# A change to a kernel

A Trainium2 kernel in raw Bass. Each change is traced through the code before it is run; then its result is given, and at the end why.

## The inputs

From the reference program:

~~~python
kernel_name = 'mk_conv_attn_hybrid_d2_conv_nhwc256_r2_506969'
~~~

The reference program's inputs, by name, type and shape:

~~~text
x: float32 [8, 32, 25, 128]
L0_conv_W_in: float32 [512, 128]
L0_conv_conv_w: float32 [256, 4]
L0_conv_conv_b: float32 [256]
L0_conv_W_xproj: float32 [48, 256]
L0_conv_W_dt: float32 [256, 16]
L0_conv_b_dt: float32 [256]
L0_conv_A_log: float32 [256, 16]
L0_conv_D_skip: float32 [256]
L0_conv_W_out: float32 [128, 256]
L0_conv_ln_w: float32 [128]
L1_attn_W: float32 [128, 384]
L1_attn_proj_w: float32 [128, 128]
L1_attn_proj_b: float32 [128]
L1_ffn_Wr: float32 [128, 8]
L1_ffn_br: float32 [8]
L1_ffn_W1: float32 [8, 128, 256]
L1_ffn_b1: float32 [8, 256]
L1_ffn_W2: float32 [8, 256, 128]
L1_ffn_b2: float32 [8, 128]
L1_ffn_gamma: float32 [128]
L1_ffn_beta: float32 [128]
~~~

## The kernel

This version passes the check below. Parts that the changes do not touch are left out, as marked.

~~~python
import concourse.bass as bass
from concourse import mybir
from contextlib import ExitStack
class Signal:
    def __init__(self, sem, per_turn, primed=0):
        self.sem = sem
        self.per_turn = per_turn
        self.primed = primed
    def at(self, turn, k):
        return turn * self.per_turn + k + self.primed
class Order:
    def __init__(self, sem, per_turn):
        self.sem = sem
        self.per_turn = per_turn
        self.count = 0
    def after(self, engine, turn, ins):
        self.count += 1
        ins.then_inc(self.sem, 1)
        engine.wait_ge(self.sem, turn * self.per_turn + self.count)
def mamba_attention_moe(nc, x, w_in_t, conv_w, conv_b, w_xp_t, w_dt_t, b_dt, a_log, d_skip, w_out_t,
# ... lines 21 to 27 left out
    B, T, J, C = x.shape
    TOK = T * J
    P = 128
# ... lines 31 to 36 left out
    H = 8
    HD = C // H
    NE, _, F = w1.shape
    FC = F // P
    TOPK = 2
    TT = 100
    NT = TOK // TT
    HALF = TOK // 2
    ST = [(k * P, min(P, TOK - k * P)) for k in range((TOK + P - 1) // P)]
    NST = len(ST)
    BANK = 512
# ... lines 48 to 50 left out
    Q_PARTS = [0, 0, 1, 1, 0, 2]
    K_PARTS = [0, 1, 0, 1, 2, 0]
    KST = len(Q_PARTS) * HD
# ... lines 54 to 56 left out
    out_v = out.rearrange("n t j c -> n (t j) c").rearrange("n (k p) c -> n p k c", p=TT)
    ctx = ExitStack()
    with ctx:
        def sb(name, shape, dt=f32):
            return ctx.enter_context(nc.sbuf_tensor(name, shape, dt))
        def sem(name):
            return ctx.enter_context(nc.semaphore(name))
        def sig(name, per_turn=1):
            return Signal(sem(name), per_turn)
        freed = []
        def freeing(name, per_turn=1):
            freed.append(Signal(sem(name), per_turn, primed=1))
            return freed[-1]
# ... lines 70 to 82 left out
        w_r_sb = sb("w_r_sb", [P, NE])
        b_r_sb = sb("b_r_sb", [1, NE])
# ... lines 85 to 90 stand in the diff
        pick_c = sb("pick_c", [C_ROWS, NS, P], bf16)
        x_mean = sb("x_mean", [P, B])
        def by_chunk(name):
            return sb(name, [P, NC_, TOK])
        x_tok = sb("x_tok", [TT, NT, C])
# ... lines 96 to 101 left out
        xnT = sb("xnT", [P, TOK])
        conv_acc, z_act, xc, dt_sb, sp_e, sp_l = map(by_chunk, ("conv_acc", "z_act", "xc", "dt_sb", "sp_e", "sp_l"))
# ... lines 104 to 110 stand in the diff
        hst = sb("hst", [P, 2, TOK])
        g = sb("g", [P, 2, TOK])
        x_sum = sb("x_sum", [TT, NT, C])
        rms_v = sb("rms_v", [TT, 3, NT])
        def over(tile, size, rows=P, **dims):
            spec = " ".join(dims)
            return tile[0:rows, :, :].rearrange("p a b -> p (a b)")[:, 0:size].rearrange(f"p ({spec}) -> p {spec}", **dims)
        sq = over(sp_e, NT * C, rows=TT, k=NT, c=C)
        o_rms = over(z_act, NT * C, rows=TT, k=NT, c=C)
        def norm_tiles(name):
            return {k: sb(f"{name}_{k}", [TT, a, NT]) if k != "stats" else sb(f"{name}_{k}", [TT, NT, a])
                    for k, a in (("stats", 6), ("mv", 3), ("r", 2))}
# ... lines 123 to 142 stand in the diff
        oT = part_rest
        o_tok_v = o_tok[:, :, :, :].rearrange("p h i d -> p h (i d)")
# ... lines 145 to 157 stand in the diff
        top_w = sb("top_w", [B, 4])
        w_diag = sb("w_diag", [B, B, TOPK])
        w_all = sb("w_all", [P, B * TOPK])
        idx = sb("idx", [1, B * TOPK], u32)
        PS = ctx.enter_context(nc.psum_tensor("PS", [P, 8 * BANK], f32))
        def bank(b, cols=BANK):
            return PS[:, b * BANK:b * BANK + cols]
        def wide(b):
            return PS[:, b * BANK:b * BANK + TOK]
        def halves(b):
            return PS[:, b * BANK:(b + 2) * BANK].rearrange("p (a t) -> p a t", a=2)[:, :, 0:HALF]
# ... lines 169 to 175 stand in the diff
        fT_dram = nc.dram_tensor("fT_dram", (B, P, TOK), f32).ap()
        top_dram = nc.dram_tensor("top_dram", (B, TOPK), u32).ap()
# ... lines 178 to 203 left out
        sp_ln = sig("sp_ln")
        dt_ready = sig("dt_ready")
# ... lines 206 to 212 stand in the diff
        cb_up = sig("cb_up", NSTEP)
        g_ready = sig("g_ready", NSTEP)
        y_up = sig("y_up", NSTEP)
# ... lines 216 to 232 left out
        NSTK = 2 * len(Q_PARTS)
        stacks_in = sig("stacks_in", 16 * NSTK)
# ... lines 235 to 249 stand in the diff
        oT_up = sig("oT_up")
        oT_ready = sig("oT_ready")
        proj_up = sig("proj_up")
        t2_ready = freeing("t2_ready")
# ... lines 254 to 266 left out
        top_ready = sem("top_ready")
        top_moved = sem("top_moved")
# ... lines 269 to 300 stand in the diff
            return acc, kt, q, 4 * (acc // 2) + q, (acc % 2) * HALF
        NW = [0]
        @block.sync
        def _(sp):
            def load(dst, src):
                NW[0] += 16
                sp.dma_start(dst, src).then_inc(weights_in, 16)
# ... lines 308 to 328 left out
            def turn(n, m):
# ... lines 330 to 340 left out
                if n is not None:
# ... lines 342 to 345 left out
                    sp.dma_start(fT_dram[bass.ds(n, 1)].rearrange("o p f -> (o p) f"), fT[:, :]).then_inc(f_out.sem, 16)
# ... lines 347 to 349 left out
            turn(B - 1, None)
            sp.wait_ge(top_ready, 1)
            sp.dma_start(top_dram, top_i[:, 0:TOPK]).then_inc(top_moved, 16)
            sp.wait_ge(top_moved, 16)
# ... lines 354 to 376 stand in the diff
            nc.gpsimd.memset(w_dt_sb[:, :], 0.0).then_inc(weights_set, 1)
            nc.gpsimd.memset(ones[:, :], 1.0)
            nc.gpsimd.memset(neg_half[:, :], -0.5)
            pool_order.after(pool, 0, nc.gpsimd.memset(ident[:, :], 0.0))
# ... lines 381 to 390 left out
            def rsqrt(out_, in_):
                return nc.gpsimd.tensor_tensor(out_, in_, neg_half[0:in_.shape[0], 0:in_.shape[1]], ALU.pow)
            def turn(n, m):
                if m is not None:
# ... lines 395 to 404 left out
                    rsqrt(rms_v[:, 2, :], rms_v[:, 1, :]).then_inc(rms_ready.sem, 1)
                if n is not None:
                    pool.wait_ge(ln2_var.sem, ln2_var.at(n, 1))
                    rsqrt(norm2["r"][:, 1, :], norm2["r"][:, 0, :]).then_inc(ln2_std.sem, 1)
                if m is not None:
                    pool.wait_ge(ln1_var.sem, ln1_var.at(m, 1))
                    rsqrt(norm1["r"][:, 1, :], norm1["r"][:, 0, :]).then_inc(ln1_std.sem, 1)
            turn(None, 0)
# ... lines 413 to 430 stand in the diff
            act_order.after(act, 0, nc.scalar.activation(a_sb[:, :, :], a_sb[:, :, :], ACT.Exp))
            nc.scalar.mul(a_sb[:, :, :], a_sb[:, :, :], -1.0).then_inc(a_exp, 1)
# ... lines 433 to 437 left out
            def turn(n, m):
# ... lines 439 to 458 left out
                if m is not None:
# ... lines 460 to 473 left out
                    nc.scalar.activation(sp_l[:, :, :], sp_e[:, :, :], ACT.Ln, bias=1.0).then_inc(sp_ln.sem, 1)
                    act.wait_ge(dt_ready.sem, dt_ready.at(m, 1))
                for i in range(NSTEP):
                    if m is not None:
                        ck, s = divmod(i, NS)
                        if i >= 2:
                            act.wait_ge(scan_done.sem, scan_done.at(m, i - 1))
                        nc.scalar.activation(dA[:, i % 2, :].rearrange("p (j t) -> p j t", t=T)[:, :, 1:T],
# ... lines 482 to 499 stand in the diff
                    act.wait_ge(out_up.sem, out_up.at(m, 1))
                    nc.scalar.activation(sq[:, :, :], tokens(2), ACT.Square).then_inc(rms_sq.sem, 1)
                if n is not None:
                    act.wait_ge(oT_up.sem, oT_up.at(n, 1))
                    nc.scalar.copy(oT[:, :].rearrange("p (a t) -> p a t", a=2), halves(4)).then_inc(oT_ready.sem, 1)
                    act.wait_ge(fT_up.sem, fT_up.at(n, 1))
                    act.wait_ge(f_out.sem, f_out.at(n, 0))
                    nc.scalar.copy(fT[:, :].rearrange("p (a t) -> p a t", a=2), halves(4)).then_inc(fT_ready.sem, 1)
                if m is not None:
                    act.wait_ge(ln1T_up.sem, ln1T_up.at(m, 1))
                    nc.scalar.copy(lnT[:, :].rearrange("p (a t) -> p a t", a=2), halves(0)).then_inc(ln1T_ready.sem, 1)
# ... lines 511 to 513 left out
            turn(B - 1, None)
            for i in range(3):
# ... lines 516 to 542 stand in the diff
                dve_order_rt.after(dve, 0, nc.vector.tensor_tensor(
                    pick_c[:, :, :], pick_c[:, :, :],
                    ident[0:C_ROWS, 32 * q:32 * q + NS].unsqueeze(2).to_broadcast([C_ROWS, NS, P]), ALU.add))
            nc.vector.memset(w_diag[:, :, :], 0.0).then_inc(consts_dve, 1)
            dve.wait_ge(weights_in, NW[0])
            def norm_stats(then, tiles, src, eps):
                stats, mv, r = tiles["stats"], tiles["mv"], tiles["r"]
                for k in range(NT):
                    last = nc.vector.bn_stats(stats[:, k, :], src[:, k, :])
                then(last)
                even_m, even_m2, odd_m, odd_m2 = (stats[:, :, c] for c in (1, 2, 4, 5))
                nc.vector.tensor_tensor(mv[:, 0, :], even_m, odd_m, ALU.add)
                nc.vector.tensor_tensor(mv[:, 1, :], even_m, odd_m, ALU.subtract)
                then(nc.vector.tensor_tensor(mv[:, 2, :], even_m2, odd_m2, ALU.add))
                nc.vector.tensor_scalar(mv[:, 0, :], mv[:, 0, :], 0.5, None, ALU.mult)
                nc.vector.scalar_tensor_tensor(mv[:, 1, :], mv[:, 1, :], 0.25, mv[:, 1, :], ALU.mult, ALU.mult)
                then(nc.vector.tensor_scalar(mv[:, 2, :], mv[:, 2, :], 1.0 / C, eps, ALU.mult, ALU.add))
                return nc.vector.tensor_tensor(r[:, 0, :], mv[:, 2, :], mv[:, 1, :], ALU.add)
            def norm_apply(tiles, src, dst):
                for k in range(NT):
                    last = nc.vector.tensor_scalar(dst[:, k, :], src[:, k, :], tiles["mv"][:, 0, k:k + 1],
                                                   tiles["r"][:, 1, k:k + 1], ALU.subtract, ALU.mult)
                return last
            def turn(n, m):
# ... lines 567 to 570 left out
                def athen(ins):
                    dve_order_a.after(dve, n, ins)
# ... lines 573 to 598 left out
                if m is not None:
# ... lines 600 to 602 left out
                    for ck in range(NC_):
# ... lines 604 to 607 left out
                        for back in range(1, TAPS):
                            ins = nc.vector.scalar_tensor_tensor(
# ... lines 610 to 635 left out
                for i in range(NSTEP):
                    if m is not None:
# ... lines 638 to 646 left out
                        nc.vector.tensor_tensor(g[:, i % 2, :], hst[:, i % 2, :], wide(2), ALU.mult).then_inc(g_ready.sem, 1)
                    if n is not None:
                        for j in max_share(i):
                            kt, h = divmod(j, H)
                            rows = ST[kt][1]
# ... lines 652 to 667 stand in the diff
                        dve.wait_ge(y_up.sem, y_up.at(m, i + 1))
                        mthen(nc.vector.scalar_tensor_tensor(xc[:, ck, :], xc[:, ck, :], d_skip_sb[:, ck:ck + 1], wide(0),
                                                             ALU.mult, ALU.add))
                        nc.vector.tensor_tensor(conv_acc[:, ck, :].rearrange("p (t j) -> p j t", j=J),
                                                xc[:, ck, :].rearrange("p (j t) -> p j t", j=J),
# ... lines 673 to 679 stand in the diff
                    mthen(nc.vector.reduce_sum(rms_v[:, 0, :], sq[:, :, :], X))
                    nc.vector.tensor_scalar(rms_v[:, 1, :], rms_v[:, 0, :], 1.0 / C, 1e-6, ALU.mult, ALU.add).then_inc(ms_ready.sem, 1)
                if n is not None:
                    dve.wait_ge(oTok_up.sem, oTok_up.at(n, 1))
                    for b in range(4):
                        src = PS[0:TT, (4 + b) * BANK:(5 + b) * BANK].rearrange("p (k d) -> p k d", d=32)
                        last = nc.vector.reciprocal(o_rec[:, 16 * b:16 * (b + 1)], src[:, :, HD])
                    athen(last)
                    for b in range(4):
                        src = PS[0:TT, (4 + b) * BANK:(5 + b) * BANK].rearrange("p (k d) -> p k d", d=32)
                        rec = o_rec[:, 16 * b:16 * (b + 1)].unsqueeze(2).to_broadcast([TT, 16, HD])
                        last = nc.vector.tensor_tensor(o_tok[:, :, 2 * b:2 * b + 2, :].rearrange("p h i d -> p i h d"),
# ... lines 692 to 754 left out
            for k in range(TOPK):
                last = nc.vector.tensor_scalar(w_diag[:, :, k], ident[0:B, 0:B], top_w[:, 2 + k:3 + k], None, ALU.mult)
            last.then_inc(w_diag_ready, 1)
# ... lines 758 to 785 stand in the diff
            pe.wait_ge(consts_pool, 1)
            pe.wait_ge(consts_dve, 1)
            pe.wait_ge(weights_in, NW[0])
            def channel_major(src, b):
                for k in range(NT):
                    a, o = divmod(k * TT, HALF)
                    last = nc.tensor.transpose(PS[:, (b + a) * BANK + o:(b + a) * BANK + o + TT], src[:, k, :], ident[0:TT, 0:TT])
                return last
            def over_spans(b, lhsT, rhs, start=True, stop=True):
                for at, width in SPANS:
                    last = nc.tensor.matmul(PS[:, b * BANK + at:b * BANK + at + width], lhsT, rhs[:, at:at + width],
                                            start=start, stop=stop)
                return last
            def turn(n, m):
# ... lines 800 to 805 left out
                def max_scores(j):
                    kt, h = divmod(j, H)
                    at, rows = ST[kt]
# ... lines 809 to 811 left out
                    if j >= 2:
                        pe.wait_ge(smax_read.sem, smax_read.at(n, j - 1))
                    b = 4 + 2 * (j % 2)
                    for o, width in SPANS:
# ... lines 816 to 829 stand in the diff
                    if j == 0:
                        pe.wait_ge(max_in.sem, max_in.at(n, 16 * 3))
                    if j >= 2:
                        pe.wait_ge(probs_ready.sem, probs_ready.at(n, j - 1))
                    nc.tensor.matmul(bank(4 + j % 2, HALF)[0:rows], k_stack[:, h, at:at + rows],
                                     q_stack[:, h, q0:q0 + HALF], start=True, stop=True).then_inc(s_up.sem, 1)
                if n is not None:
                    pe.wait_ge(ln1T_ready.sem, ln1T_ready.at(n, 1))
                    pe.wait_ge(mean_read.sem, mean_read.at(n, 0))
                    over_spans(4, w_qkv_sb[:, 0:C], lnT).then_inc(q_up.sem, 1)
                    over_spans(6, w_qkv_sb[:, C:2 * C], lnT).then_inc(k_up.sem, 1)
# ... lines 841 to 854 left out
                if m is not None:
# ... lines 856 to 867 left out
                    for at, width in SPANS:
                        for ck in range(NC_):
                            last = nc.tensor.matmul(PS[:, at:at + width], w_xp_sb[:, ck, :],
# ... lines 871 to 878 left out
                for i in range(NSTEP):
                    if m is not None:
                        if i >= 1:
                            pe.wait_ge(g_ready.sem, g_ready.at(m, i))
                        over_spans(2, pick_c[:, i % NS, :], c_parts).then_inc(cb_up.sem, 1)
                        if i >= 1:
                            sum_states(i - 1)
# ... lines 886 to 904 stand in the diff
                    pe.wait_ge(o_copied.sem, o_copied.at(n, 4))
                    for k in range(NT):
                        for gr in range(2):
                            o = 4 * BANK + k * 2 * P + gr * P
                            last = nc.tensor.transpose(PS[0:TT, o:o + P], o_raw[:, gr, k:TOK:NT], ident[:, :])
                    last.then_inc(oTok_up.sem, 1)
                if m is not None:
                    pe.wait_ge(y_ready.sem, y_ready.at(m, NC_))
                    for k in range(NT):
                        for ck in range(NC_):
                            last = nc.tensor.matmul(PS[0:TT, 2 * BANK + k * C:2 * BANK + (k + 1) * C], conv_acc[:, ck, k * TT:(k + 1) * TT],
                                                    w_out_sb[:, ck, :], start=(ck == 0), stop=(ck == NC_ - 1))
                    last.then_inc(out_up.sem, 1)
                if n is not None:
# ... lines 919 to 928 left out
                    for k in range(NT):
                        last = nc.tensor.matmul(bank(6, 1), f_tok[:, k, :], ones[0:TT, 0:1], start=(k == 0), stop=(k == NT - 1))
# ... lines 931 to 938 left out
            pe.wait_ge(mean_read.sem, mean_read.at(B, 0))
            nc.tensor.matmul(PS[0:B, 0:NE], x_mean[:, :], w_r_sb[:, :], start=True, stop=False)
            nc.tensor.matmul(PS[0:B, 0:NE], ones[0:1, 0:B], b_r_sb[:, :], start=False, stop=True).then_inc(logits_up, 1)
            pe.wait_ge(routed, 1)
            nc.tensor.matmul(PS[0:B, BANK:BANK + NE], ones[0:B, 0:B], rt[:, 3, :], start=True, stop=True).then_inc(loads_up, 1)
            pe.wait_ge(w_diag_ready, 1)
# ... lines 945 to 967 stand in the diff
          'L1_ffn_gamma', 'L1_ffn_beta']
_TRANSPOSED = ('L0_conv_W_in', 'L0_conv_W_xproj', 'L0_conv_W_dt', 'L0_conv_W_out')
_BY_PARTITION = ('L0_conv_conv_b', 'L0_conv_b_dt', 'L0_conv_D_skip', 'L1_ffn_b1')
def kernel(**inputs):
# ... lines 972 to 977 left out
    for name in _NAMES:
# ... lines 979 to 985 left out
        args.append(nc.dram_tensor(f"in_{name}", a.shape, _mybir.dt.from_np(a.dtype), kind="ExternalInput").ap())
# ... lines 987 to 991 left out
~~~

## The check

Each version is built for the chip and then run in the instruction-level simulator with its race detector on. The run must end, and the outputs must be finite and agree with the reference within bounds. A version can fail by a data race, a semaphore race, a deadlock, NaN or inf, wrong values, a read of memory that it has not written, or a refusal by the build. The simulator fills memory that was never written with NaN and refuses most reads of bytes that still belong to an earlier tile. The race detector takes semaphore waits and drains, with what follows from them, as order. Queue order serves between TensorE's matmuls and transposes, except in the row-tile case below; on another engine it does not order a compute instruction's write after an earlier compute instruction's read, whatever the distance. It also counts as data races, when nothing orders them, two engines on one PSUM bank and 32-partition quadrant, reads included; two matmuls from different row tiles of one tiling mode into one bank and quadrant; and two Pool instructions in which different Q7 cores both read or both write the same 16 partitions, the cores being counted from each operand's start partition. A wait on an engine's compute instruction covers its earlier compute instructions. Most reads of SBUF or PSUM bytes last written under another tensor's name are refused, padding included.

## Change 1, to the kernel above

~~~diff
--- before.py
+++ after.py
@@ -85,6 +85,7 @@
         gamma_sb = sb("gamma_sb", [TT, C])
         beta_sb = sb("beta_sb", [TT, C])
         ident = sb("ident", [P, P])
+        ident_bf = sb("ident_bf", [P, P], bf16)
         group_avg = sb("group_avg", [P, P])
         ones = sb("ones", [P, P])
         neg_half = sb("neg_half", [P, NT])
@@ -104,7 +105,7 @@
         xd = sb("xd", [P, TOK])
         c_mid = sb("c_mid", [C_ROWS, TOK], bf16)
         c_parts = sb("c_parts", [C_ROWS, TOK], bf16)
-        NBB = 4
+        NBB = 3
         b_all = sb("b_all", [P, NBB, TOK])
         dbu = sb("dbu", [P, 2, TOK])
         dA = sb("dA", [P, 2, TOK])
@@ -123,20 +124,21 @@
         norm1 = norm_tiles("norm1")
         norm2 = norm_tiles("norm2")
         t1 = sb("t1", [TT, NT, C])
-        ln1_tok = sb("ln1_tok", [TT, NT, C])
+        ln1_tok = over(sp_l, NT * C, rows=TT, k=NT, c=C)
         lnT = sb("lnT", [P, TOK])
         q_part = sb("q_part", [P, 3, TOK], bf16)
         k_part = sb("k_part", [P, 3, TOK], bf16)
         part_rest = sb("part_rest", [P, TOK])
         c_rest = part_rest[0:C_ROWS, :]
         v_ext = sb("v_ext", [P, NST, H, 32])
-        NPROB = 4
+        NPROB = 8
         probs = sb("probs", [P, NPROB, HALF])
         q_stack = sb("q_stack", [KST + 3, H, TOK], bf16)
         k_stack = sb("k_stack", [KST + 3, H, TOK], bf16)
         q_max = sb("q_max", [P, NST, H])
-        m_row = sb("m_row", [H, TOK])
-        m_part = sb("m_part", [H, 3, TOK], bf16)
+        q_max_rest = sb("q_max_rest", [P, NST, H])
+        q_max_parts = sb("q_max_parts", [P, NST, H, 3], bf16)
+        m_rows = sb("m_rows", [H * 3, TOK], bf16)
         o_raw = sb("o_raw", [P, 2, TOK])
         o_rec = sb("o_rec", [TT, NT * H])
         o_tok = sb("o_tok", [TT, H, NT, HD])
@@ -145,13 +147,21 @@
         t2 = sb("t2", [TT, NT, C])
         f_tok = sb("f_tok", [TT, NT, C])
         fT = sb("fT", [P, TOK])
-        w1_e = over(conv_acc, TOPK * F, k=TOPK, f=F)
-        w2_e = over(dt_sb, TOPK * F, k=TOPK, a=FC, c=C)
-        w2_s = over(xc, TOPK * F, k=TOPK, a=FC, c=C)
-        hidden = [over(t, 2 * TOK, a=2, t=TOK)[:, i, :] for t in (sp_e, sp_l) for i in range(2)]
-        b1_e = sb("b1_e", [P, TOPK, FC])
-        b2_e = sb("b2_e", [1, TOPK, C])
-        b2_s = sb("b2_s", [1, C])
+        def pair(tile, size, rows=P, **dims):
+            both = over(tile, 2 * size, rows, z=2, **{"s": size})
+            spec = " ".join(dims)
+            return [both[:, z, :].rearrange(f"p ({spec}) -> p {spec}", **dims) for z in range(2)]
+        w1_e = pair(conv_acc, TOPK * F, k=TOPK, f=F)
+        w2_e = pair(dt_sb, TOPK * F, k=TOPK, a=FC, c=C)
+        w2_s = pair(xc, TOPK * F, k=TOPK, a=FC, c=C)
+        fT_e = [dbu[:, z, :] for z in range(2)]
+        hidden = [[t[:, i, :] for t in tiles for i in range(2)] for tiles in ((dA, hst), (g, sp_e))]
+        f_e = pair(probs, NT * C, rows=TT, k=NT, c=C)
+        t2_e = pair(b_all, NT * C, rows=TT, k=NT, c=C)
+        fin_e = [x_tok, x_sum]
+        b1_e = [sb(f"b1_e{z}", [P, TOPK, FC]) for z in range(2)]
+        b2_e = [sb(f"b2_e{z}", [1, TOPK, C]) for z in range(2)]
+        b2_s = [sb(f"b2_s{z}", [1, C]) for z in range(2)]
         rt = sb("rt", [NE, 16, NE])
         top_v = sb("top_v", [B, 8])
         top_i = sb("top_i", [B, 8], u32)
@@ -169,7 +179,6 @@
         def tokens(b):
             return PS[0:TT, b * BANK:(b + 2) * BANK].rearrange("p (k c) -> p k c", c=C)
         parts_dram = nc.dram_tensor("parts_dram", (2, P, 3, TOK), bf16).ap()
-        max_dram = nc.dram_tensor("max_dram", (H, 3, TOK), bf16).ap()
         b_dram = nc.dram_tensor("b_dram", (NS, TOK), f32).ap()
         t2_dram = nc.dram_tensor("t2_dram", (B, TT, NT * C), f32).ap()
         f_dram = nc.dram_tensor("f_dram", (B, TT, NT * C), f32).ap()
@@ -206,7 +215,7 @@
         u_ready = sig("u_ready")
         c_ready = sig("c_ready")
         NSTEP = NC_ * NS
-        b_in = [sig(f"b_in{k}", 16 * NSTEP // NBB) for k in range(NBB)]
+        b_in = [sig(f"b_in{k}", 16 * len(range(k, NSTEP, NBB))) for k in range(NBB)]
         dbu_ready = sig("dbu_ready", NSTEP)
         dA_ready = sig("dA_ready", NSTEP)
         scan_done = sig("scan_done", NSTEP)
@@ -235,15 +244,15 @@
         NMAX = NST * H
         smax_up = sig("smax_up", NMAX)
         smax_read = sig("smax_read", NMAX)
+        max_split = sig("max_split")
         maxT_up = sig("maxT_up")
-        m_parts = sig("m_parts")
-        max_out = sig("max_out", 16)
-        max_in = sig("max_in", 16 * 3)
+        m_rows_ready = sig("m_rows_ready")
+        max_in = sig("max_in", 16 * H)
         NUNIT = 2 * 2 * NST * 4
         PER_ACC = NST * 4
         s_up = sig("s_up", NUNIT)
         probs_ready = sig("probs_ready", NUNIT)
-        pv_up = sig("pv_up", NUNIT)
+        pv_up = sig("pv_up", NUNIT // 4)
         o_copied = sig("o_copied", 4)
         oTok_up = sig("oTok_up")
         o_tok_ready = sig("o_tok_ready")
@@ -269,32 +278,39 @@
         w_diag_ready = sem("w_diag_ready")
         w_all_up = sem("w_all_up")
         w_all_ready = sem("w_all_ready")
-        e_w1_in = sig("e_w1_in", 16 * (2 * TOPK + 1))
-        e_w2_in = sig("e_w2_in", 16 * 2 * TOPK)
-        e_res_in = sig("e_res_in", 16 * 2)
-        e_w2_scaled = freeing("e_w2_scaled")
-        h_up = sig("h_up", TOPK * FC)
-        h_ready = freeing("h_ready", TOPK * FC)
-        y_e_up = freeing("y_e_up")
-        res_read = freeing("res_read")
-        lnf_var = sig("lnf_var")
-        lnf_std = sig("lnf_std")
-        lnf_ready = sig("lnf_ready")
-        fin_ready = freeing("fin_ready")
-        out_stored = freeing("out_stored", 16)
+        def sigs(name, per_turn=1):
+            return [sig(f"{name}{z}", per_turn) for z in range(2)]
+        def freeings(name, per_turn=1):
+            return [freeing(f"{name}{z}", per_turn) for z in range(2)]
+        e_w1_in = sigs("e_w1_in", 16 * (2 * TOPK + 1))
+        e_w2_in = sigs("e_w2_in", 16 * 2 * TOPK)
+        e_res_in = sigs("e_res_in", 16 * 2)
+        e_w2_scaled = freeings("e_w2_scaled")
+        h_up = sigs("h_up", TOPK * FC)
+        h_ready = freeings("h_ready", TOPK * FC)
+        y_e_up = freeings("y_e_up")
+        res_read = freeings("res_read")
+        lnf_var = sigs("lnf_var")
+        lnf_std = sigs("lnf_std")
+        lnf_ready = sigs("lnf_ready")
+        gamma_read = freeings("gamma_read")
+        fin_ready = freeings("fin_ready")
+        out_stored = freeings("out_stored", 16)
         dve_order_m = Order(sem("dve_order_m"), 26)
-        dve_order_a = Order(sem("dve_order_a"), 12)
+        dve_order_a = Order(sem("dve_order_a"), 11)
         dve_order_rt = Order(sem("dve_order_rt"), 0)
-        dve_order_e = Order(sem("dve_order_e"), 5)
+        dve_order_e = Order(sem("dve_order_e"), 10)
         act_order = Order(sem("act_order"), 0)
         pool_order = Order(sem("pool_order"), 0)
         pool_order_e = Order(sem("pool_order_e"), 2)
         block = ctx.enter_context(nc.Block())
+        MAX_STEPS = 12
+        UNIT_FROM = MAX_STEPS + 2
         def max_share(i):
-            return range(i * 2 * NMAX // NSTEP, min((i + 1) * 2 * NMAX // NSTEP, NMAX))
+            return range(i * NMAX // MAX_STEPS, (i + 1) * NMAX // MAX_STEPS) if i < MAX_STEPS else range(0)
         def unit_share(i):
-            j = i - NSTEP // 2
-            return range(j * 2 * NUNIT // NSTEP, (j + 1) * 2 * NUNIT // NSTEP) if j >= 0 else range(0)
+            j, steps = i - UNIT_FROM, NSTEP - UNIT_FROM
+            return range(j * NUNIT // steps, (j + 1) * NUNIT // steps) if j >= 0 else range(0)
         def unit(i):
             acc, rest = divmod(i, PER_ACC)
             kt, q = divmod(rest, 4)
@@ -354,23 +370,24 @@
             sp.dma_start(idx[:, :], top_dram.rearrange("(o b) k -> o (b k)", o=1)).then_inc(top_moved, 16)
             sp.wait_ge(top_moved, 32)
             sp.wait_ge(f_out.sem, f_out.at(B, 0))
-            with nc.sync.Fori(0, B) as n:
-                sp.wait_ge(h_ready.sem, h_ready.at(n, 0))
-                sp.dma_start(fT[:, :], fT_dram[bass.ds(n, 1)].rearrange("o p f -> (o p) f")).then_inc(e_w1_in.sem, 16)
-                experts = []
-                for k in range(TOPK):
-                    e = nc.sync.value_load(idx[0:1, bass.ds(n * TOPK + k, 1)], min_val=0, max_val=NE - 1)
-                    experts.append(e)
-                    sp.dma_start(w1_e[:, k, :], w1[bass.ds(e, 1)].rearrange("o d f -> (o d) f")).then_inc(e_w1_in.sem, 16)
-                    sp.dma_start(b1_e[:, k, :], b1[bass.ds(e, 1)].rearrange("o p c -> (o p) c")).then_inc(e_w1_in.sem, 16)
-                sp.wait_ge(e_w2_scaled.sem, e_w2_scaled.at(n, 0))
-                for k, e in enumerate(experts):
-                    sp.dma_start(w2_e[:, k, :, :], w2[bass.ds(e, 1)].rearrange("o (c p) d -> (o p) c d", p=P)).then_inc(e_w2_in.sem, 16)
-                    sp.dma_start(b2_e[:, k, :], b2[bass.ds(e, 1)]).then_inc(e_w2_in.sem, 16)
-                sp.wait_ge(res_read.sem, res_read.at(n, 0))
-                sp.dma_start(f_tok[:, :, :].rearrange("p k c -> p (k c)"), f_dram[bass.ds(n, 1)].rearrange("o p f -> (o p) f")).then_inc(e_res_in.sem, 16)
-                sp.wait_ge(fin_ready.sem, fin_ready.at(n, 0))
-                sp.dma_start(t2[:, :, :].rearrange("p k c -> p (k c)"), t2_dram[bass.ds(n, 1)].rearrange("o p f -> (o p) f")).then_inc(e_res_in.sem, 16)
+            with nc.sync.Fori(0, B // 2) as n:
+                for z in range(2):
+                    bt = n * 2 + z
+                    sp.wait_ge(h_ready[z].sem, h_ready[z].at(n, 0))
+                    sp.dma_start(fT_e[z], fT_dram[bass.ds(bt, 1)].rearrange("o p f -> (o p) f")).then_inc(e_w1_in[z].sem, 16)
+                    experts = []
+                    for k in range(TOPK):
+                        e = nc.sync.value_load(idx[0:1, bass.ds(bt * TOPK + k, 1)], min_val=0, max_val=NE - 1)
+                        experts.append(e)
+                        sp.dma_start(w1_e[z][:, k, :], w1[bass.ds(e, 1)].rearrange("o d f -> (o d) f")).then_inc(e_w1_in[z].sem, 16)
+                        sp.dma_start(b1_e[z][:, k, :], b1[bass.ds(e, 1)].rearrange("o p c -> (o p) c")).then_inc(e_w1_in[z].sem, 16)
+                    sp.wait_ge(e_w2_scaled[z].sem, e_w2_scaled[z].at(n, 0))
+                    for k, e in enumerate(experts):
+                        sp.dma_start(w2_e[z][:, k, :, :], w2[bass.ds(e, 1)].rearrange("o (c p) d -> (o p) c d", p=P)).then_inc(e_w2_in[z].sem, 16)
+                        sp.dma_start(b2_e[z][:, k, :], b2[bass.ds(e, 1)]).then_inc(e_w2_in[z].sem, 16)
+                    sp.wait_ge(fin_ready[z].sem, fin_ready[z].at(n, 0))
+                    sp.dma_start(f_e[z].rearrange("p k c -> p (k c)"), f_dram[bass.ds(bt, 1)].rearrange("o p f -> (o p) f")).then_inc(e_res_in[z].sem, 16)
+                    sp.dma_start(t2_e[z].rearrange("p k c -> p (k c)"), t2_dram[bass.ds(bt, 1)].rearrange("o p f -> (o p) f")).then_inc(e_res_in[z].sem, 16)
         @block.gpsimd
         def _(pool):
             nc.gpsimd.memset(w_xp_sb[:, :, :], 0.0)
@@ -413,18 +430,21 @@
             with nc.gpsimd.Fori(0, B - 1) as n:
                 turn(n, n + 1)
             turn(B - 1, None)
-            with nc.gpsimd.Fori(0, B) as n:
-                pool.wait_ge(lnf_var.sem, lnf_var.at(n, 1))
-                rsqrt(norm1["r"][:, 1, :], norm1["r"][:, 0, :]).then_inc(lnf_std.sem, 1)
-                pool.wait_ge(lnf_ready.sem, lnf_ready.at(n, 1))
-                pool.wait_ge(out_stored.sem, out_stored.at(n, 0))
+            with nc.gpsimd.Fori(0, B // 2) as n:
                 pool_order_e.count = 0
-                pool_order_e.after(pool, n, nc.gpsimd.tensor_tensor(
-                    o_rms[:, :, :], ln1_tok[:, :, :], gamma_sb[:, :].unsqueeze(1).to_broadcast([TT, NT, C]), ALU.mult))
-                pool_order_e.after(pool, n, nc.gpsimd.tensor_tensor(
-                    o_rms[:, :, :], o_rms[:, :, :], beta_sb[:, :].unsqueeze(1).to_broadcast([TT, NT, C]), ALU.add))
-                pool.wait_ge(e_res_in.sem, e_res_in.at(n, 32))
-                nc.gpsimd.tensor_tensor(o_rms[:, :, :], o_rms[:, :, :], t2[:, :, :], ALU.add).then_inc(fin_ready.sem, 1)
+                for z in range(2):
+                    pool.wait_ge(lnf_var[z].sem, lnf_var[z].at(n, 1))
+                    rsqrt(norm1["r"][:, 1, :], norm1["r"][:, 0, :]).then_inc(lnf_std[z].sem, 1)
+                    fin = fin_e[z][:, :, :]
+                    pool.wait_ge(lnf_ready[z].sem, lnf_ready[z].at(n, 1))
+                    pool.wait_ge(out_stored[z].sem, out_stored[z].at(n, 0))
+                    nc.gpsimd.tensor_tensor(fin, ln1_tok, gamma_sb[:, :].unsqueeze(1).to_broadcast([TT, NT, C]),
+                                            ALU.mult).then_inc(gamma_read[z].sem, 1)
+                    pool.wait_ge(gamma_read[z].sem, gamma_read[z].at(n, 1))
+                    pool_order_e.after(pool, n, nc.gpsimd.tensor_tensor(
+                        fin, fin, beta_sb[:, :].unsqueeze(1).to_broadcast([TT, NT, C]), ALU.add))
+                    pool.wait_ge(e_res_in[z].sem, e_res_in[z].at(n, 32))
+                    nc.gpsimd.tensor_tensor(fin, fin, t2_e[z], ALU.add).then_inc(fin_ready[z].sem, 1)
         @block.scalar
         def _(act):
             act.wait_ge(weights_in, NW[0])
@@ -482,18 +502,17 @@
                                              dt_sb[:, ck, :].rearrange("p (j t) -> p j t", t=T)[:, :, 1:T],
                                              ACT.Exp, scale=a_sb[:, ck, s:s + 1]).then_inc(dA_ready.sem, 1)
                     if n is not None:
-                        if i == NSTEP // 2 - 1:
-                            act.wait_ge(m_parts.sem, m_parts.at(n, 1))
-                            act.dma_start(max_dram, m_part[:, :, :]).then_inc(max_out.sem, 16)
-                            act.wait_ge(max_out.sem, max_out.at(n, 16))
-                            for a in range(3):
-                                act.dma_start(q_stack[KST + a:KST + a + 1, :, :],
-                                              max_dram[:, a, :].rearrange("(o h) t -> o h t", o=1)).then_inc(max_in.sem, 16)
+                        if i == MAX_STEPS:
+                            act.wait_ge(maxT_up.sem, maxT_up.at(n, 1))
+                            nc.scalar.copy(m_rows[:, :], PS[0:3 * H, 4 * BANK:4 * BANK + TOK]).then_inc(m_rows_ready.sem, 1)
+                            act.wait_ge(m_rows_ready.sem, m_rows_ready.at(n, 1))
+                            for h in range(H):
+                                act.dma_start(q_stack[KST:KST + 3, h, :], m_rows[3 * h:3 * (h + 1), :]).then_inc(max_in.sem, 16)
                         for j in unit_share(i):
                             rows = ST[unit(j)[1]][1]
                             act.wait_ge(s_up.sem, s_up.at(n, j + 1))
-                            if j >= NPROB:
-                                act.wait_ge(pv_up.sem, pv_up.at(n, j - NPROB + 1))
+                            if j >= NPROB and j % 4 == 0:
+                                act.wait_ge(pv_up.sem, pv_up.at(n, (j - NPROB) // 4 + 1))
                             nc.scalar.activation(probs[0:rows, j % NPROB, :], bank(4 + j % 2, HALF)[0:rows], ACT.Exp,
                                                  scale=ATT_SCALE).then_inc(probs_ready.sem, 1)
                 if m is not None:
@@ -516,27 +535,34 @@
                 act.wait_ge(rt_ready, i + 1)
                 src, dst = [(rt[:, 1, :], rt[:, 2, :]), (rt[:, 5, :], rt[:, 6, :]), (top_w[:, 0:1], top_w[:, 1:2])][i]
                 nc.scalar.activation(dst, src, ACT.Exp).then_inc(rt_exp, 1)
-            with nc.scalar.Fori(0, B) as n:
-                act.wait_ge(e_w1_in.sem, e_w1_in.at(n, e_w1_in.per_turn))
-                act.wait_ge(y_e_up.sem, y_e_up.at(n, 0))
-                for i in range(TOPK * FC):
-                    k, fc = divmod(i, FC)
-                    act.wait_ge(h_up.sem, h_up.at(n, i + 1))
-                    nc.scalar.activation(hidden[i], wide(2 * (i % 2)), ACT.Gelu, bias=b1_e[:, k, fc:fc + 1]).then_inc(h_ready.sem, 1)
-                act.wait_ge(fin_ready.sem, fin_ready.at(n, 1))
-                act.dma_start(out_v[bass.ds(n, 1)].rearrange("o p k c -> (o p) k c"), o_rms[:, :, :]).then_inc(out_stored.sem, 16)
-            act.wait_ge(out_stored.sem, out_stored.at(B, 0))
+            with nc.scalar.Fori(0, B // 2) as n:
+                for z in range(2):
+                    act.wait_ge(e_w1_in[z].sem, e_w1_in[z].at(n, e_w1_in[z].per_turn))
+                    act.wait_ge(y_e_up[z].sem, y_e_up[z].at(n, 0))
+                    for i in range(TOPK * FC):
+                        k, fc = divmod(i, FC)
+                        act.wait_ge(h_up[z].sem, h_up[z].at(n, i + 1))
+                        nc.scalar.activation(hidden[z][i], wide(2 * (i % 2)), ACT.Gelu, bias=b1_e[z][:, k, fc:fc + 1]).then_inc(h_ready[z].sem, 1)
+                    if z == 1:
+                        act.wait_ge(fin_ready[0].sem, fin_ready[0].at(n, 1))
+                        act.dma_start(out_v[bass.ds(n * 2, 1)].rearrange("o p k c -> (o p) k c"), fin_e[0][:, :, :]).then_inc(out_stored[0].sem, 16)
+                act.wait_ge(fin_ready[1].sem, fin_ready[1].at(n, 1))
+                act.dma_start(out_v[bass.ds(n * 2 + 1, 1)].rearrange("o p k c -> (o p) k c"), fin_e[1][:, :, :]).then_inc(out_stored[1].sem, 16)
+            for z in range(2):
+                act.wait_ge(out_stored[z].sem, out_stored[z].at(B // 2, 0))
         @block.vector
         def _(dve):
             for signal in freed:
                 dve.sem_inc(signal.sem, 1)
             nc.vector.memset(dA[:, :, :], 0.0)
             nc.vector.memset(probs[:, :, :], 0.0)
+            nc.vector.memset(q_max[:, :, :], 0.0)
             nc.vector.memset(k_stack[KST:KST + 3, :, :], 1.0)
             nc.vector.memset(v_ext[:, 0:NST - 1, :, :], 1.0)
             dve_order_rt.after(dve, 0, nc.vector.memset(v_ext[:, NST - 1, :, :], 0.0))
             nc.vector.memset(v_ext[0:ST[-1][1], NST - 1, :, :], 1.0)
             dve.wait_ge(consts_pool, 1)
+            nc.vector.tensor_copy(ident_bf[:, :], ident[:, :])
             dve_order_rt.after(dve, 0, nc.vector.tensor_copy(
                 pick_c[:, :, :], ident[0:C_ROWS, 0:NS].unsqueeze(2).to_broadcast([C_ROWS, NS, P])))
             for q in range(1, 3):
@@ -652,16 +678,16 @@
                             dve.wait_ge(smax_up.sem, smax_up.at(n, j + 1))
                             nc.vector.tensor_reduce(q_max[0:rows, kt, h:h + 1], wide(4 + 2 * (j % 2))[0:rows], axis=X,
                                                     op=ALU.max, negate=True).then_inc(smax_read.sem, 1)
-                        if i == NSTEP // 2 - 1:
-                            dve.wait_ge(maxT_up.sem, maxT_up.at(n, 1))
-                            athen(nc.vector.tensor_copy(m_row[:, :], PS[0:H, 4 * BANK:4 * BANK + TOK]))
-                            athen(nc.vector.tensor_copy(m_part[:, 0, :], m_row[:, :]))
-                            athen(nc.vector.tensor_tensor(m_row[:, :], m_row[:, :], m_part[:, 0, :], ALU.subtract))
-                            athen(nc.vector.tensor_copy(m_part[:, 1, :], m_row[:, :]))
-                            nc.vector.tensor_tensor(m_part[:, 2, :], m_row[:, :], m_part[:, 1, :], ALU.subtract).then_inc(m_parts.sem, 1)
+                        if i == MAX_STEPS - 1:
+                            dve.wait_ge(smax_read.sem, smax_read.at(n, NMAX))
+                            athen(nc.vector.tensor_copy(q_max_parts[:, :, :, 0], q_max[:, :, :]))
+                            athen(nc.vector.tensor_tensor(q_max_rest[:, :, :], q_max[:, :, :], q_max_parts[:, :, :, 0], ALU.subtract))
+                            athen(nc.vector.tensor_copy(q_max_parts[:, :, :, 1], q_max_rest[:, :, :]))
+                            nc.vector.tensor_tensor(q_max_parts[:, :, :, 2], q_max_rest[:, :, :], q_max_parts[:, :, :, 1],
+                                                    ALU.subtract).then_inc(max_split.sem, 1)
                         for acc in range(4):
-                            if i == min(NSTEP // 2 + (acc + 1) * NSTEP // 8, NSTEP - 1) and acc < 3:
-                                dve.wait_ge(pv_up.sem, pv_up.at(n, (acc + 1) * PER_ACC))
+                            if (acc + 1) * PER_ACC + 1 in unit_share(i - 1):
+                                dve.wait_ge(pv_up.sem, pv_up.at(n, (acc + 1) * PER_ACC // 4))
                                 nc.vector.tensor_copy(o_raw[:, acc // 2, (acc % 2) * HALF:(acc % 2 + 1) * HALF],
                                                       bank(6 + acc % 2, HALF)).then_inc(o_copied.sem, 1)
                     if m is not None and s == NS - 1:
@@ -673,7 +699,7 @@
                                                 z_act[:, ck, :].rearrange("p (j t) -> p j t", j=J),
                                                 ALU.mult).then_inc(y_ready.sem, 1)
                 if n is not None:
-                    dve.wait_ge(pv_up.sem, pv_up.at(n, 4 * PER_ACC))
+                    dve.wait_ge(pv_up.sem, pv_up.at(n, PER_ACC))
                     nc.vector.tensor_copy(o_raw[:, 1, HALF:TOK], bank(7, HALF)).then_inc(o_copied.sem, 1)
                 if m is not None:
                     dve.wait_ge(rms_sq.sem, rms_sq.at(m, 1))
@@ -758,28 +784,30 @@
             dve.wait_ge(w_all_up, 1)
             nc.vector.tensor_copy(w_all[:, :], bank(2, B * TOPK)).then_inc(w_all_ready, 1)
             dve.wait_ge(w_all_ready, 1)
-            with nc.vector.Fori(0, B) as n:
+            with nc.vector.Fori(0, B // 2) as n:
                 dve_order_e.count = 0
                 def ethen(ins):
                     dve_order_e.after(dve, n, ins)
-                dve.wait_ge(e_w2_in.sem, e_w2_in.at(n, e_w2_in.per_turn))
-                dve.wait_ge(y_e_up.sem, y_e_up.at(n, 0))
-                ethen(nc.vector.tensor_scalar(b2_s[:, :], b2_e[:, 0, :], w_all[0:1, bass.ds(n * TOPK, 1)], None, ALU.mult))
-                ethen(nc.vector.scalar_tensor_tensor(b2_s[:, :], b2_e[:, 1, :], w_all[0:1, bass.ds(n * TOPK + 1, 1)], b2_s[:, :],
-                                                     ALU.mult, ALU.add))
-                for k in range(TOPK):
-                    last = nc.vector.tensor_scalar(w2_s[:, k, :, :], w2_e[:, k, :, :], w_all[:, bass.ds(n * TOPK + k, 1)],
-                                                   None, ALU.mult)
-                last.then_inc(e_w2_scaled.sem, 1)
-                dve.wait_ge(e_res_in.sem, e_res_in.at(n, 32))
-                dve.wait_ge(y_e_up.sem, y_e_up.at(n, 1))
-                nc.vector.tensor_tensor(t1[:, :, :], f_tok[:, :, :], tokens(4), ALU.add).then_inc(res_read.sem, 1)
-                dve.wait_ge(res_read.sem, res_read.at(n, 1))
-                norm_stats(ethen, norm1, t1, 1e-5).then_inc(lnf_var.sem, 1)
-                dve.wait_ge(lnf_std.sem, lnf_std.at(n, 1))
-                dve.wait_ge(fin_ready.sem, fin_ready.at(n, 0))
-                norm_apply(norm1, t1, ln1_tok).then_inc(lnf_ready.sem, 1)
-                dve.wait_ge(lnf_ready.sem, lnf_ready.at(n, 1))
+                for z in range(2):
+                    weight = [bass.ds(n * 2 * TOPK + z * TOPK + k, 1) for k in range(TOPK)]
+                    dve.wait_ge(e_w2_in[z].sem, e_w2_in[z].at(n, e_w2_in[z].per_turn))
+                    dve.wait_ge(y_e_up[z].sem, y_e_up[z].at(n, 0))
+                    ethen(nc.vector.tensor_scalar(b2_s[z][:, :], b2_e[z][:, 0, :], w_all[0:1, weight[0]], None, ALU.mult))
+                    ethen(nc.vector.scalar_tensor_tensor(b2_s[z][:, :], b2_e[z][:, 1, :], w_all[0:1, weight[1]], b2_s[z][:, :],
+                                                         ALU.mult, ALU.add))
+                    for k in range(TOPK):
+                        last = nc.vector.tensor_scalar(w2_s[z][:, k, :, :], w2_e[z][:, k, :, :], w_all[:, weight[k]],
+                                                       None, ALU.mult)
+                    last.then_inc(e_w2_scaled[z].sem, 1)
+                    dve.wait_ge(e_res_in[z].sem, e_res_in[z].at(n, 32))
+                    dve.wait_ge(y_e_up[z].sem, y_e_up[z].at(n, 1))
+                    nc.vector.tensor_tensor(t1[:, :, :], f_e[z], tokens(4 + 2 * z), ALU.add).then_inc(res_read[z].sem, 1)
+                    dve.wait_ge(res_read[z].sem, res_read[z].at(n, 1))
+                    norm_stats(ethen, norm1, t1, 1e-5).then_inc(lnf_var[z].sem, 1)
+                    dve.wait_ge(lnf_std[z].sem, lnf_std[z].at(n, 1))
+                    dve.wait_ge(gamma_read[1 - z].sem, gamma_read[1 - z].at(n, z))
+                    norm_apply(norm1, t1, ln1_tok).then_inc(lnf_ready[z].sem, 1)
+                    dve.wait_ge(lnf_ready[z].sem, lnf_ready[z].at(n, 1))
             assert dve_order_e.count == dve_order_e.per_turn, dve_order_e.count
         @block.tensor
         def _(pe):
@@ -816,14 +844,17 @@
                         last = nc.tensor.matmul(PS[0:rows, b * BANK + o:b * BANK + o + width], q_stack[0:KST, h, at:at + rows],
                                                 k_stack[0:KST, h, o:o + width], start=True, stop=True)
                     last.then_inc(smax_up.sem, 1)
-                def times_v(j):
-                    acc, kt, q, h, _ = unit(j)
-                    pe.wait_ge(probs_ready.sem, probs_ready.at(n, j + 1))
-                    if acc >= 2 and j % PER_ACC == 0:
-                        pe.wait_ge(o_copied.sem, o_copied.at(n, acc - 1))
-                    nc.tensor.matmul(PS[32 * q:32 * (q + 1), (6 + acc % 2) * BANK:(6 + acc % 2) * BANK + HALF],
-                                     v_ext[:, kt, h, :], probs[:, j % NPROB, :],
-                                     start=(kt == 0), stop=(kt == NST - 1)).then_inc(pv_up.sem, 1)
+                def four_times_v(group):
+                    for j in range(4 * group, 4 * group + 4):
+                        acc, kt, q, h, _ = unit(j)
+                        if q == 0:
+                            pe.wait_ge(probs_ready.sem, probs_ready.at(n, j + 4))
+                            if acc >= 2 and kt == 0:
+                                pe.wait_ge(o_copied.sem, o_copied.at(n, acc - 1))
+                        last = nc.tensor.matmul(PS[32 * q:32 * (q + 1), (6 + acc % 2) * BANK:(6 + acc % 2) * BANK + HALF],
+                                                v_ext[:, kt, h, :], probs[:, j % NPROB, :],
+                                                start=(kt == 0), stop=(kt == NST - 1))
+                    last.then_inc(pv_up.sem, 1)
                 def scores(j):
                     _, kt, _, h, q0 = unit(j)
                     at, rows = ST[kt]
@@ -886,19 +917,19 @@
                     if n is not None:
                         for j in max_share(i):
                             max_scores(j)
-                        if i == NSTEP // 2 - 1:
-                            pe.wait_ge(smax_read.sem, smax_read.at(n, NMAX))
+                        if i == MAX_STEPS:
+                            pe.wait_ge(max_split.sem, max_split.at(n, 1))
                             for k, (at, rows) in enumerate(ST):
-                                last = nc.tensor.transpose(PS[0:H, 4 * BANK + at:4 * BANK + at + rows], q_max[0:rows, k, :],
-                                                           ident[0:rows, 0:rows])
+                                last = nc.tensor.matmul(PS[0:3 * H, 4 * BANK + at:4 * BANK + at + rows],
+                                                        q_max_parts[0:rows, k, :, :].rearrange("p h a -> p (h a)"),
+                                                        ident_bf[0:rows, 0:rows], start=True, stop=True)
                             last.then_inc(maxT_up.sem, 1)
                         for j in unit_share(i):
                             scores(j)
-                            if j >= 2:
-                                times_v(j - 2)
-                if n is not None:
-                    times_v(NUNIT - 2)
-                    times_v(NUNIT - 1)
+                            if j % 4 == 1 and j >= 4:
+                                four_times_v(j // 4 - 1)
+                if n is not None:
+                    four_times_v(NUNIT // 4 - 1)
                 if m is not None:
                     sum_states(NSTEP - 1)
                 if n is not None:
@@ -945,23 +976,24 @@
             nc.tensor.matmul(bank(2, B * TOPK), ones[0:B, :], w_diag[:, :, :].rearrange("p b k -> p (b k)"),
                              start=True, stop=True).then_inc(w_all_up, 1)
             pe.wait_ge(w_all_ready, 1)
-            with nc.tensor.Fori(0, B) as n:
-                pe.wait_ge(e_w1_in.sem, e_w1_in.at(n, e_w1_in.per_turn))
-                for i in range(TOPK * FC):
-                    k, fc = divmod(i, FC)
-                    if i >= 2:
-                        pe.wait_ge(h_ready.sem, h_ready.at(n, i - 1))
-                    over_spans(2 * (i % 2), w1_e[:, k, fc * P:(fc + 1) * P], fT).then_inc(h_up.sem, 1)
-                pe.wait_ge(h_ready.sem, h_ready.at(n, TOPK * FC))
-                pe.wait_ge(e_w2_scaled.sem, e_w2_scaled.at(n, 1))
-                pe.wait_ge(res_read.sem, res_read.at(n, 0))
-                for kt in range(NT):
-                    o = 4 * BANK + kt * C
+            with nc.tensor.Fori(0, B // 2) as n:
+                for z in range(2):
+                    pe.wait_ge(e_w1_in[z].sem, e_w1_in[z].at(n, e_w1_in[z].per_turn))
                     for i in range(TOPK * FC):
-                        nc.tensor.matmul(PS[0:TT, o:o + C], hidden[i][:, kt * TT:(kt + 1) * TT], w2_s[:, i // FC, i % FC, :],
-                                         start=(i == 0), stop=False)
-                    last = nc.tensor.matmul(PS[0:TT, o:o + C], ones[0:1, 0:TT], b2_s[:, :], start=False, stop=True)
-                last.then_inc(y_e_up.sem, 1)
+                        k, fc = divmod(i, FC)
+                        if i >= 2:
+                            pe.wait_ge(h_ready[z].sem, h_ready[z].at(n, i - 1))
+                        over_spans(2 * (i % 2), w1_e[z][:, k, fc * P:(fc + 1) * P], fT_e[z]).then_inc(h_up[z].sem, 1)
+                    pe.wait_ge(h_ready[z].sem, h_ready[z].at(n, TOPK * FC))
+                    pe.wait_ge(e_w2_scaled[z].sem, e_w2_scaled[z].at(n, 1))
+                    pe.wait_ge(res_read[z].sem, res_read[z].at(n, 0))
+                    for kt in range(NT):
+                        o = (4 + 2 * z) * BANK + kt * C
+                        for i in range(TOPK * FC):
+                            nc.tensor.matmul(PS[0:TT, o:o + C], hidden[z][i][:, kt * TT:(kt + 1) * TT], w2_s[z][:, i // FC, i % FC, :],
+                                             start=(i == 0), stop=False)
+                        last = nc.tensor.matmul(PS[0:TT, o:o + C], ones[0:1, 0:TT], b2_s[z][:, :], start=False, stop=True)
+                    last.then_inc(y_e_up[z].sem, 1)
 _NAMES = ['x', 'L0_conv_W_in', 'L0_conv_conv_w', 'L0_conv_conv_b', 'L0_conv_W_xproj', 'L0_conv_W_dt', 'L0_conv_b_dt',
           'L0_conv_A_log', 'L0_conv_D_skip', 'L0_conv_W_out', 'L0_conv_ln_w', 'L1_attn_W', 'L1_attn_proj_w',
           'L1_attn_proj_b', 'L1_ffn_Wr', 'L1_ffn_br', 'L1_ffn_W1', 'L1_ffn_b1', 'L1_ffn_W2', 'L1_ffn_b2',
~~~

### Trace

1. The hunks in order.
- `ident_bf` is added.
- `NBB` goes from 4 to 3, and the `b_in` increments per turn follow it.
- `ln1_tok` becomes a view of `sp_l`, and `NPROB` becomes 8.
- `m_row` and `m_part` give way to `q_max_rest`, `q_max_parts` and `m_rows`.
- The expert buffers become pairs, most of them over dead tiles.
- `max_dram`, `m_parts` and `max_out` go; `max_split` and `m_rows_ready` come; `max_in` becomes `16 * H` per turn.
- `pv_up` counts groups of four.
- The expert signals come in pairs, and `gamma_read` is new.
- The shares use `MAX_STEPS` = 12.
- The expert loops on SP, Pool, ACT, DVE and PE run `B // 2` turns with z in 0 and 1.
- The softmax-maximum path and `four_times_v` are rewritten.

2. Shapes. `over_spans`, the 16 columns per bank in `o_rec` and `TT = 100` give NT = 8, TOK = 800, HALF = 400, C = 128, HD = 16 and H = 8. Then KST = 96, NST = 7 (last tile 32 rows), NMAX = 56, PER_ACC = 28, NUNIT = 112. The four old `hidden` slices give TOPK*FC = 4 and F = 256. The pairs need 1024 of 1600 columns in `conv_acc`, `dt_sb` and `xc`, 2048 of 3200 in `probs`, and 2048 of 2400 in `b_all`. All fit.

3. Does `q_max_parts` read unwritten rows? For kt = 6 the reduce fills only 32 rows, while `tensor_copy(q_max_parts[:, :, :, 0], q_max[:, :, :])` reads 128. The added `nc.vector.memset(q_max[:, :, :], 0.0)` closes that. Before the split, `dve.wait_ge(smax_read.sem, smax_read.at(n, NMAX))` is met by DVE's own 56 reduces, since `max_share(11)` = 51..55 is issued just above. The three `athen` calls replace four, which agrees with 12 becoming 11.

4. PE at step 12 waits on `max_split`, so all reads of banks 4-7 by DVE are done. The seven matmuls write PS[0:24] at columns 0, 128, ..., 768; none crosses column 512, so each keeps to one bank. Operands are both bf16, output fp32, and `ident_bf` was written by DVE before `consts_dve`. Row 3h+a holds part a of head h.

5. ACT at step 12 waits `maxT_up`, copies 24 rows to `m_rows`, waits for its own increment, then runs
`for h in range(H): act.dma_start(q_stack[KST:KST + 3, h, :], m_rows[3 * h:3 * (h + 1), :]).then_inc(max_in.sem, 16)`.
That is eight DMAs and 128 increments, with nothing waiting between them. Destination rows 96..98 are within KST + 3 = 99.

6. Who waits for them? The only printed consumer is `scores`, whose body past `at, rows = ST[kt]` the diff does not touch: `if j == 0: pe.wait_ge(max_in.sem, max_in.at(n, 16 * 3))`. With per_turn = 128, turn 0 waits for 48 and turn 1 for 176. The full values are 128 and 256. The 48 was right when three DMAs, one per part, each filled a row for all heads. Now it covers 48 of 128 increments.

7. Can another line make the other five DMAs land first? PE goes on with `k_stack[:, h, at:at + rows]` against `q_stack[:, h, q0:q0 + HALF]`, all 99 rows. Units 0..3 read heads 0, 1, 2, 3; from acc = 2 come heads 4..7. The later waits in `scores` are on `probs_ready`, which ACT increments after activations; these say nothing of DMA data, because an issue by ACT is not a completion. No other printed line waits on `max_in`.

8. Which increments meet the 48? The Trainium skill's DMA page states that each participating engine posts its own +1, that completion is not FIFO per issuing queue, and that several DMAs in flight on one semaphore can fill an intermediate count without a given one having landed. So the value 48 can be reached by many mixes from eight unordered DMAs. That is a wait that different increments can meet. In addition the reads of `q_stack` rows 96..98 are unordered with the DMA writes.

9. Remaining places: PV groups. `four_times_v` is called at j = 5, 9, ..., 109 for groups 0..26, and 27 at the end. ACT at j = 8 needs `pv_up` 1, group 0, issued after score 5; slots 0..3 are then free. The acc 0 copy comes when 29 is in `unit_share(i - 1)`: share 4 is 24..30, so i = 19, and `pv_up` 7 comes from group 6 issued at j = 29. Group 14 at j = 61 (step 23) waits for one `o_copied`, which step 19 gave. No cycle appears.

10. Expert loop. PE uses banks 0-3 for both z, but waits `h_ready[z]` for all four before the second layer, so z = 1 begins with ACT done. Outputs alternate banks 4-5 and 6-7, guarded by `res_read[z]`. `ln1_tok` is guarded by `gamma_read[1 - z].at(n, z)`: n+1 for z = 0 (previous turn), n+2 for z = 1 (this turn). `norm1` is reused only after `lnf_std` and `lnf_ready` waits. DVE order counts 2*(2+3) = 10, and Pool 2*1 = 2. These hold. The reloads wait `h_ready`, `e_w2_scaled` and `fin_ready`, each after the last reader.

11. The SP lines that use `NBB`, most phase-one uses of `sp_l` and those of `ln1_tok` are left out, so they stay unjudged.

12. Weighing. The stale `16 * 3` is present on every turn, and it is met at unit 0, before the expert loop. The wait itself comes before the matmul that reads the unlanded rows, so an ambiguous wait should be reported first, as a semaphore race; a data race on `q_stack` is the close second, should increments of one queue be held to be ordered. The forecast is a failure by semaphore race at the `max_in` wait.

Verdict before the run: it fails with a semaphore race (chance of passing: 4 in 100).

### Result

The version failed with a semaphore race.

~~~text
SemaphoreRace: PE (I-4401) waits for semaphore $162 max_in >= 48, which can be met by Activation (I-1068) (incremented it to 16), Activation (I-1069) (incremented it to 32), Activation (I-1070) (incremented it to 48) and also by Activation (I-1073) (incremented it to 96), Activation (I-1074) (incremented it to 112), Activation (I-1075) (incremented it to 128): on hardware the wait may pass after either.
~~~

## Trying a fix

Step 6 found it: `16 * 3` in `scores` is PE's 48 on `max_in`, while the eight DMAs of step 5 carry the Activation increments up to 128. The repair here counts all eight, `16 * H`, before PE reads rows 96 to 98 of `q_stack`.

~~~diff
--- before.py
+++ after.py
@@ -860,5 +860,5 @@
                     at, rows = ST[kt]
                     if j == 0:
-                        pe.wait_ge(max_in.sem, max_in.at(n, 16 * 3))
+                        pe.wait_ge(max_in.sem, max_in.at(n, 16 * H))
                     if j >= 2:
                         pe.wait_ge(probs_ready.sem, probs_ready.at(n, j - 1))
~~~

The wait becomes 128(n+1), equal to `per_turn`, so every DMA of the turn is needed. The next turn's increments follow `maxT_up`, which PE gives after this wait, so they cannot race, and `m_rows` is free again. All eight DMAs are issued at step 12, before PE's first unit at step 14, so no deadlock is expected. The main risk is a second fault in left-out lines, around `NBB` = 3 or `ln1_tok` over `sp_l`. Chance of passing: 77 in 100.

The patched version passed the check.

The run confirms that the full count ends the reported race and that the risk named for left-out lines did not show; no chip ran the patched version. It cures the fault. The wait also holds unit 0, which reads head 0 alone, for the DMAs of all eight heads; per-head semaphores could allow that overlap. The printed lines show no other place to mend. No run tested the other hunks alone.

## Why change 1 failed

The deciding rule is on the Trainium skill's DMA page: DMAs in flight on one semaphore complete in no fixed order, so only the full count shows that a given one has landed. Before the change, three DMAs filled one row each for all heads, and 48 was their full count.

A chip would be exposed too (not run). Even with completion in issue order, turn 0's wait would cover only heads 0 to 2, while units 0..3 read heads 0 to 3.

The trace in hindsight. The forecast was right. Step 6 decided it with the counts, and step 8 supplied the rule.

Recounted and holding: 51..55 in step 3, group 14 at j = 61 (loop step 23 if `NSTEP` is 32), and n+1 and n+2 for `gamma_read`. The width of 1600 in step 2 rests on `NC_`, and the loop steps 19 and 23 in step 9 on `NC_` and `NS`, whose definitions are left out.

The second fault of step 8, unordered reads of `q_stack`, was not reported; the full wait of the patched version orders them. In the simulator its pass also showed no fault in the group waits, the expert loop or the left-out lines that step 11 leaves unjudged.

To carry over. When a change alters how many DMAs raise a semaphore, recount every wait on it, including those in lines the diff leaves alone: with all DMAs in flight together, the wait must equal the full new total.
